# Pool gather loop of the second layer's sorted-edge stage: a small memset to a scratch tile after each indirect gather

A Trainium2 kernel in raw Bass, reviewed for correctness before it was run.

## The reference

~~~python
import numpy as np
import jax
import jax.numpy as jnp
def _softmax(x, axis=-1):
    return jax.nn.softmax(x, axis=axis)
def _gelu(x):
    return jax.nn.gelu(x, approximate=True)
def _silu(x):
    return jax.nn.silu(x)
def _sigmoid(x):
    return jax.nn.sigmoid(x)
def _layernorm(x, axis=-1, eps=1e-05):
    m = jnp.mean(x, axis=axis, keepdims=True)
    v = jnp.var(x, axis=axis, keepdims=True)
    return (x - m) / jnp.sqrt(v + eps)
def _scatter_add(tgt, idx, src, axis=0):
    return tgt.at[idx].add(src)
def _segment_sum(src, seg, n):
    return jax.ops.segment_sum(src, seg, n)
kernel_name = 'mk_gnn_resnorm_d2_gnn_r8_a703b8'
def setup_inputs(seed: int=0):
    np.random.seed(seed)
    _w = jnp.asarray
    def _rec_inputs():
        import jax
        import jax.numpy as jnp
        _gk = jax.random.key(seed)
        x = -1.686e-05 + 1 * jax.random.normal(jax.random.fold_in(_gk, 1), (6250, 160), jnp.float32)
        src = jax.random.randint(jax.random.fold_in(_gk, 2), (200000,), 0, 6250, jnp.int32)
        dst = jax.random.randint(jax.random.fold_in(_gk, 3), (200000,), 0, 6250, jnp.int32)
        _o = jnp.argsort(dst, stable=True)
        src = src[_o]
        dst = dst[_o]
        edge_attr_16 = -0.000191324 + 0.999809 * jax.random.normal(jax.random.fold_in(_gk, 12), (200000, 16), jnp.float32)
        edge_attr_32 = 0.000196303 + 1.00016 * jax.random.normal(jax.random.fold_in(_gk, 13), (200000, 32), jnp.float32)
        edge_attr_4 = 0.000126197 + 0.999763 * jax.random.normal(jax.random.fold_in(_gk, 14), (200000, 4), jnp.float32)
        node_vec1 = -0.00915711 + 0.999674 * jax.random.normal(jax.random.fold_in(_gk, 16), (6250, 1), jnp.float32)
        return (x, src, dst, edge_attr_16, edge_attr_32, edge_attr_4, node_vec1)
    x, src, dst, edge_attr_16, edge_attr_32, edge_attr_4, node_vec1 = _rec_inputs()
    def _L0_gnn_setup():
        import jax, jax.numpy as jnp
        import numpy as np
        MUL0_N, MUL1_N = (64, 32)
        MUL0_E, MUL1_E = (8, 8)
        MUL0_H, MUL1_H = (64, 32)
        N_NODES, N_EDGES = (6250, 100000)
        D_NODE = MUL0_N + 3 * MUL1_N
        D_EDGE = MUL0_E + 3 * MUL1_E
        D_HID = MUL0_H + 3 * MUL1_H
        def _split(x, mul0, mul1):
            s = x[..., :mul0]
            v = x[..., mul0:].reshape(x.shape[0], mul1, 3)
            return (s, v)
        def fctp_messages(x, e, W1, W2, W3, W4):
            xs, xv = _split(x, MUL0_N, MUL1_N)
            es, ev = _split(e, MUL0_E, MUL1_E)
            inv_sqrt2 = 1.0 / np.sqrt(2.0)
            s1 = jnp.einsum('ea,eb,abc->ec', xs, es, W1) * (1.0 / np.sqrt(MUL0_N * MUL0_E))
            s2 = jnp.einsum('eai,ebi,abc->ec', xv, ev, W2) * (1.0 / (np.sqrt(3.0) * np.sqrt(MUL1_N * MUL1_E)))
            out_s = (s1 + s2) * inv_sqrt2
            v1 = jnp.einsum('ea,ebi,abc->eci', xs, ev, W3) * (1.0 / np.sqrt(MUL0_N * MUL1_E))
            v2 = jnp.einsum('eai,eb,abc->eci', xv, es, W4) * (1.0 / np.sqrt(MUL1_N * MUL0_E))
            out_v = (v1 + v2) * inv_sqrt2
            return jnp.concatenate([out_s, out_v.reshape(out_v.shape[0], -1)], axis=-1)
        key = jax.random.key(seed)
        ks = jax.random.split(key, 12)
        node_features = jax.random.normal(ks[0], (N_NODES, D_NODE), dtype=jnp.float32)
        edge_index = jax.random.randint(ks[1], (2, N_EDGES), 0, N_NODES, dtype=jnp.int64)
        edge_attr_tensor = jax.random.normal(ks[2], (N_EDGES, D_EDGE), dtype=jnp.float32)
        node_attr_scalar_raw = jax.random.normal(ks[3], (N_NODES, 1), dtype=jnp.float32)
        W1 = jax.random.normal(ks[4], (MUL0_N, MUL0_E, MUL0_H), dtype=jnp.float32)
        W2 = jax.random.normal(ks[5], (MUL1_N, MUL1_E, MUL0_H), dtype=jnp.float32)
        W3 = jax.random.normal(ks[6], (MUL0_N, MUL1_E, MUL1_H), dtype=jnp.float32)
        W4 = jax.random.normal(ks[7], (MUL1_N, MUL0_E, MUL1_H), dtype=jnp.float32)
        Wm = jax.random.normal(ks[8], (D_HID, D_HID), dtype=jnp.float32) / np.sqrt(D_HID)
        bm = jnp.zeros((D_HID,), dtype=jnp.float32)
        Wu = jax.random.normal(ks[9], (D_NODE + D_HID, D_NODE), dtype=jnp.float32) / np.sqrt(D_NODE + D_HID)
        bu = jnp.zeros((D_NODE,), dtype=jnp.float32)
        return {'node_features': node_features, 'edge_index': edge_index, 'edge_attr_tensor': edge_attr_tensor, 'node_attr_scalar_raw': node_attr_scalar_raw, 'W1': W1, 'W2': W2, 'W3': W3, 'W4': W4, 'Wm': Wm, 'bm': bm, 'Wu': Wu, 'bu': bu}
    _L0_gnn_all = _L0_gnn_setup()
    _L0_gnn_in = {k: v for k, v in _L0_gnn_all.items() if k in ('W1', 'W2', 'W3', 'W4', 'Wm', 'bm', 'Wu', 'bu')}
    del _L0_gnn_all
    def _L1_gnn_setup():
        import jax, jax.numpy as jnp
        import numpy as np
        N = 2500
        E = 40000
        MUL0 = 64
        MUL1 = 32
        FC_IN = 16
        FC_H = 64
        WNUM = 192
        key = jax.random.key(seed)
        ks = jax.random.split(key, 16)
        return {'x': jax.random.normal(ks[0], (N, MUL0 + 3 * MUL1), jnp.float32), 'node_attr': jnp.ones((N, 1), jnp.float32), 'edge_scalars': jax.random.normal(ks[1], (E, FC_IN), jnp.float32), 'edge_attr_sh': jax.random.normal(ks[2], (E, 4), jnp.float32), 'edge_src': jax.random.randint(ks[3], (E,), 0, N), 'edge_dst': jax.random.randint(ks[4], (E,), 0, N), 'Wfc1': jax.random.normal(ks[5], (FC_IN, FC_H), jnp.float32), 'Wfc2': jax.random.normal(ks[6], (FC_H, WNUM), jnp.float32), 'Wsc0': jax.random.normal(ks[7], (MUL0, MUL0), jnp.float32), 'Wsc1': jax.random.normal(ks[8], (MUL1, MUL1), jnp.float32), 'Wl1_0': jax.random.normal(ks[9], (MUL0, MUL0), jnp.float32), 'Wl1_1': jax.random.normal(ks[10], (MUL1, MUL1), jnp.float32), 'Wl2_s': jax.random.normal(ks[11], (MUL0 + MUL1, MUL0), jnp.float32), 'Wl2_v': jax.random.normal(ks[12], (MUL0 + MUL1, MUL1), jnp.float32), 'Wa': 0.1 * jax.random.normal(ks[13], (MUL0 + MUL1, 1), jnp.float32)}
    _L1_gnn_all = _L1_gnn_setup()
    _L1_gnn_in = {k: v for k, v in _L1_gnn_all.items() if k in ('Wfc1', 'Wfc2', 'Wsc0', 'Wsc1', 'Wl1_0', 'Wl1_1', 'Wl2_s', 'Wl2_v', 'Wa')}
    del _L1_gnn_all
    return {'x': x, 'src': src, 'dst': dst, 'edge_attr_16': edge_attr_16, 'edge_attr_32': edge_attr_32, 'edge_attr_4': edge_attr_4, 'node_vec1': node_vec1, 'L0_gnn_W1': _L0_gnn_in['W1'], 'L0_gnn_W2': _L0_gnn_in['W2'], 'L0_gnn_W3': _L0_gnn_in['W3'], 'L0_gnn_W4': _L0_gnn_in['W4'], 'L0_gnn_Wm': _L0_gnn_in['Wm'], 'L0_gnn_bm': _L0_gnn_in['bm'], 'L0_gnn_Wu': _L0_gnn_in['Wu'], 'L0_gnn_bu': _L0_gnn_in['bu'], 'L1_gnn_Wfc1': _L1_gnn_in['Wfc1'], 'L1_gnn_Wfc2': _L1_gnn_in['Wfc2'], 'L1_gnn_Wsc0': _L1_gnn_in['Wsc0'], 'L1_gnn_Wsc1': _L1_gnn_in['Wsc1'], 'L1_gnn_Wl1_0': _L1_gnn_in['Wl1_0'], 'L1_gnn_Wl1_1': _L1_gnn_in['Wl1_1'], 'L1_gnn_Wl2_s': _L1_gnn_in['Wl2_s'], 'L1_gnn_Wl2_v': _L1_gnn_in['Wl2_v'], 'L1_gnn_Wa': _L1_gnn_in['Wa']}
def reference(x, src, dst, edge_attr_16, edge_attr_32, edge_attr_4, node_vec1, L0_gnn_W1, L0_gnn_W2, L0_gnn_W3, L0_gnn_W4, L0_gnn_Wm, L0_gnn_bm, L0_gnn_Wu, L0_gnn_bu, L1_gnn_Wfc1, L1_gnn_Wfc2, L1_gnn_Wsc0, L1_gnn_Wsc1, L1_gnn_Wl1_0, L1_gnn_Wl1_1, L1_gnn_Wl2_s, L1_gnn_Wl2_v, L1_gnn_Wa):
    import jax
    import jax.numpy as jnp
    def _L0_gnn_ref(node_features, edge_index, edge_attr_tensor, node_attr_scalar_raw, W1, W2, W3, W4, Wm, bm, Wu, bu):
        import jax, jax.numpy as jnp
        import numpy as np
        MUL0_N, MUL1_N = (64, 32)
        MUL0_E, MUL1_E = (8, 8)
        MUL0_H, MUL1_H = (64, 32)
        N_NODES, N_EDGES = (6250, 100000)
        D_NODE = MUL0_N + 3 * MUL1_N
        D_EDGE = MUL0_E + 3 * MUL1_E
        D_HID = MUL0_H + 3 * MUL1_H
        def _split(x, mul0, mul1):
            s = x[..., :mul0]
            v = x[..., mul0:].reshape(x.shape[0], mul1, 3)
            return (s, v)
        def fctp_messages(x, e, W1, W2, W3, W4):
            xs, xv = _split(x, MUL0_N, MUL1_N)
            es, ev = _split(e, MUL0_E, MUL1_E)
            inv_sqrt2 = 1.0 / np.sqrt(2.0)
            s1 = jnp.einsum('ea,eb,abc->ec', xs, es, W1) * (1.0 / np.sqrt(MUL0_N * MUL0_E))
            s2 = jnp.einsum('eai,ebi,abc->ec', xv, ev, W2) * (1.0 / (np.sqrt(3.0) * np.sqrt(MUL1_N * MUL1_E)))
            out_s = (s1 + s2) * inv_sqrt2
            v1 = jnp.einsum('ea,ebi,abc->eci', xs, ev, W3) * (1.0 / np.sqrt(MUL0_N * MUL1_E))
            v2 = jnp.einsum('eai,eb,abc->eci', xv, es, W4) * (1.0 / np.sqrt(MUL1_N * MUL0_E))
            out_v = (v1 + v2) * inv_sqrt2
            return jnp.concatenate([out_s, out_v.reshape(out_v.shape[0], -1)], axis=-1)
        row, col = (edge_index[0], edge_index[1])
        tp = fctp_messages(node_features[col], edge_attr_tensor, W1, W2, W3, W4)
        messages = tp @ Wm + bm
        agg = jax.ops.segment_sum(messages, row, num_segments=N_NODES)
        upd = jnp.concatenate([node_features, agg], axis=-1) @ Wu + bu
        return node_features + upd
    def _L1_gnn_ref(x, node_attr, edge_scalars, edge_attr_sh, edge_src, edge_dst, Wfc1, Wfc2, Wsc0, Wsc1, Wl1_0, Wl1_1, Wl2_s, Wl2_v, Wa):
        import jax, jax.numpy as jnp
        import numpy as np
        N = 2500
        E = 40000
        MUL0 = 64
        MUL1 = 32
        FC_IN = 16
        FC_H = 64
        WNUM = 192
        n = x.shape[0]
        x0 = x[:, :MUL0]
        x1 = x[:, MUL0:].reshape(n, MUL1, 3)
        a = node_attr
        h = jax.nn.silu(edge_scalars @ (Wfc1 / jnp.sqrt(jnp.float32(FC_IN))))
        w = h @ (Wfc2 / jnp.sqrt(jnp.float32(FC_H)))
        w0 = w[:, :64]
        w1 = w[:, 64:128]
        w2 = w[:, 128:160]
        w3 = w[:, 160:192]
        inv8 = 1.0 / jnp.sqrt(jnp.float32(MUL0))
        inv32 = 1.0 / jnp.sqrt(jnp.float32(MUL1))
        sc = jnp.concatenate([x0 @ Wsc0 * a * inv8, (jnp.einsum('num,uv->nvm', x1, Wsc1) * a[..., None] * inv32).reshape(n, 3 * MUL1)], axis=1)
        f0 = x0 @ Wl1_0 * a * inv8
        f1 = jnp.einsum('num,uv->nvm', x1, Wl1_1) * a[..., None] * inv32
        e0 = f0[edge_src]
        e1 = f1[edge_src]
        sh0 = edge_attr_sh[:, :1]
        sh1 = edge_attr_sh[:, 1:4]
        mid0 = w0 * e0 * sh0
        mid1 = w3 * jnp.einsum('eum,em->eu', e1, sh1) / jnp.sqrt(3.0)
        mid2 = w1[:, :, None] * e0[:, :, None] * sh1[:, None, :]
        mid3 = w2[:, :, None] * e1 * sh0[:, :, None]
        cnt = jnp.clip(jax.ops.segment_sum(jnp.ones(edge_dst.shape, x.dtype), edge_dst, num_segments=n), 1.0)
        def smean(v):
            s = jax.ops.segment_sum(v, edge_dst, num_segments=n)
            return s / cnt.reshape((n,) + (1,) * (v.ndim - 1))
        n0, n1 = (smean(mid0), smean(mid1))
        n2, n3 = (smean(mid2), smean(mid3))
        scal = jnp.concatenate([n0, n1], axis=1)
        vec = jnp.concatenate([n2, n3], axis=1)
        inv96 = 1.0 / jnp.sqrt(jnp.float32(MUL0 + MUL1))
        alpha = scal @ Wa * a * inv96
        out_s = scal @ Wl2_s * a * inv96
        out_v = jnp.einsum('num,uv->nvm', vec, Wl2_v) * a[..., None] * inv96
        conv = jnp.concatenate([out_s, out_v.reshape(n, 3 * MUL1)], axis=1)
        return sc + alpha * conv
    edge_index = jnp.stack([src, dst])
    x = _layernorm(x + _L0_gnn_ref(x, edge_index, edge_attr_32, node_vec1, L0_gnn_W1, L0_gnn_W2, L0_gnn_W3, L0_gnn_W4, L0_gnn_Wm, L0_gnn_bm, L0_gnn_Wu, L0_gnn_bu), axis=-1)
    x = _layernorm(x + _L1_gnn_ref(x, node_vec1, edge_attr_16, edge_attr_4, src, dst, L1_gnn_Wfc1, L1_gnn_Wfc2, L1_gnn_Wsc0, L1_gnn_Wsc1, L1_gnn_Wl1_0, L1_gnn_Wl1_1, L1_gnn_Wl2_s, L1_gnn_Wl2_v, L1_gnn_Wa), axis=-1)
    return x
_drawn_inputs = setup_inputs
def setup_inputs(seed=0):
    import zlib
    import numpy as np
    out = dict(_drawn_inputs(seed))
    spreads = {'L0_gnn_bm': (0.0, 0.1), 'L0_gnn_bu': (0.0, 0.38)}
    factors = {'edge_attr_16': 8.0,
     'edge_attr_4': 8.0,
     'L1_gnn_Wfc1': 8.0,
     'L1_gnn_Wfc2': 8.0,
     'L1_gnn_Wl1_0': 8.0,
     'L1_gnn_Wl1_1': 8.0,
     'L1_gnn_Wl2_s': 8.0,
     'L1_gnn_Wl2_v': 8.0,
     'L1_gnn_Wa': 8.0}
    for name, (base, spread) in spreads.items():
        noise = np.random.default_rng([zlib.crc32(name.encode()), seed]).standard_normal(out[name].shape)
        drawn = base * np.exp(spread * noise) if base else spread * noise
        out[name] = jnp.asarray(drawn.astype(out[name].dtype))
    for name, factor in factors.items():
        out[name] = (out[name] * factor).astype(out[name].dtype)
    return out
~~~

## The kernel before

This version passed the check below.

Parts that the change does not touch are left out, as marked.

~~~python
import concourse.bass as bass
from concourse import mybir
from contextlib import ExitStack, nullcontext
import numpy as np
fp32 = mybir.dt.float32
bf16 = mybir.dt.bfloat16
i32 = mybir.dt.int32
ALU = mybir.AluOpType
ACT = mybir.ActivationFunctionType
AX = mybir.AxisListType
P = 128
N_NODES = 6250
N_EDGES = 200000
GROUPS = 8
Q = GROUPS // 4
TILES = 1568
STEPS = TILES // GROUPS
SLOTS = P * TILES
NODE_TILES = 50
NODE_ROWS = NODE_TILES * P
PAD_NODE = NODE_ROWS - 1
ROUND = 32
HI, LO = 32, 64
LO_BITS = 6
SPAN = 8
VW = 8
EP = 16
EPOCHS = TILES // EP
BLOCKS = -(-TILES // P)
SRC_BUCKETS = -(-N_NODES // P)
GROUP_ROWS = 512
GROUP_UNROLL = 16
GROUP_ROUNDS = -(-((N_EDGES + SRC_BUCKETS * (GROUP_ROWS - 1)) // GROUP_ROWS) // GROUP_UNROLL)
GROUPS_MAX = GROUP_ROUNDS * GROUP_UNROLL
TRASH = GROUPS_MAX * GROUP_ROWS
MSG = 162
PAD_TILES = TILES - N_EDGES // P
SPANS = 7
SPANC = TILES // SPANS
SPAN_PAIRS = SPANC // (2 * EP)
UNITS = SRC_BUCKETS // SPAN_PAIRS
QUAD = 4
QUADS = TILES // QUAD
QUAD_EDGES = QUAD * P
LAST_QUAD = N_EDGES // QUAD_EDGES
NODE_BUCKETS = -(-N_NODES // 32)
NODES_OUT = -(-N_NODES // P)
DONE_LAG = 2
SLOTS_E = 16
# ... lines 50 to 62 left out
def alloc_rank(ctx, nc, g, banks, counts_only, stage="", beside=None):
    R = Rank()
    def sb(n, s, d=fp32):
        return ctx.enter_context(nc.sbuf_tensor(f"{stage}{g.name}_{n}", s, d))
    def sem(n):
        return nc.alloc_semaphore(name=f"{stage}{g.name}_{n}")
# ... lines 69 to 372 left out
def rank_constants(groupings):
    k = np.arange(P)
    gp, hi = k // 32, k % 32
    out = {
        "iota": np.tile(np.arange(P, dtype=np.float32), (P, 1)),
        "ident": np.eye(P, dtype=np.float32),
        "not_earlier": np.tile(-(k[:, None] >= k[None, :]).astype(np.float32), (1, Q)),
# ... lines 380 to 386 left out
    out["group_no"] = np.tile(np.arange(GROUPS_MAX, dtype=np.float32), (P, 1))
# ... lines 388 to 397 left out
CHUNK = 2 * GROUPS
CHUNKS = TILES // CHUNK
class Scatter:
    def __init__(self, ctx, nc, s_begun, name, width):
        self.name, self.width = name, width
        self.stage = ctx.enter_context(nc.sbuf_tensor(f"{name}_stage", [P, 2, CHUNK, width], fp32))
        self.place = ctx.enter_context(nc.sbuf_tensor(f"{name}_place", [P, 2, CHUNK], i32))
        self.s_in = [nc.alloc_semaphore(name=f"{name}_in{r}") for r in range(2)]
        self.s_out = [nc.alloc_semaphore(name=f"{name}_out{r}") for r in range(2)]
        self.s_begun = s_begun
        self.s_staged = nc.alloc_semaphore(name=f"{name}_staged")
# ... lines 409 to 442 left out
def load_rank_constants(nc, ctx, sem, A, ident, ident16, iota, first, stage="", needed=None):
    G0, G1 = A["groupings"]
    def sb(n, s, d=fp32):
        return ctx.enter_context(nc.sbuf_tensor(stage + n, s, d))
# ... lines 447 to 476 left out
def gnn_kernel(nc, A, out, scratch):
    D0 = 160
    NS, NV = 64, 32
    VG = 4
# ... lines 481 to 487 left out
    WIN = P
    rec0, rec1, f_tab, base_tab = scratch["rec0"], scratch["rec1"], scratch["f"], scratch["base"]
    outer = ExitStack()
    with outer:
        def sb_in(ctx, stage=""):
            return lambda n, s, d=fp32: ctx.enter_context(nc.sbuf_tensor(stage + n, s, d))
        def ps_in(ctx, stage=""):
            return lambda n, s, d=fp32: ctx.enter_context(nc.psum_tensor(stage + n, s, d))
        def sem_in(ctx, stage=""):
            return lambda n: ctx.enter_context(nc.semaphore(stage + n))
# ... lines 498 to 516 left out
        msgs = nc.dram_tensor("messages", (TRASH + PAD_TILES * P, MSG), fp32, kind="Internal").ap()
# ... lines 518 to 520 left out
        with nc.cleanup_on_exit(), ExitStack() as ctx:
            sb, ps = sb_in(ctx), ps_in(ctx)
            def sem(n):
                return nc.alloc_semaphore(name=n)
            C = load_rank_constants(nc, ctx, sem, A, ident, ident16, iota, True)
# ... lines 526 to 556 left out
            with ExitStack() as pro:
                sb, ps = sb_in(pro), ps_in(pro)
                FULL, REST = TILES // P, TILES % P
                COLS = BLOCKS * P
# ... lines 561 to 826 left out
            with ExitStack() as main:
# ... lines 828 to 847 left out
                BANKS = len(ps_m)
# ... lines 849 to 852 left out
                YEV = 12
# ... lines 854 to 862 left out
                QB, QR = QUADS // P, QUADS % P
# ... lines 864 to 868 left out
                S_, X_, Y_, Z_ = slice(NV, NV + NS), slice(0, NV), slice(NV + NS, P), slice(P, D0)
                BZ, BS, BX, BY = (slice(8 * b, 8 * b + 8) for b in range(4))
                with nc.Block(no_gpsimd_drain=True) as block:
# ... lines 872 to 920 left out
                    def _(dve):
# ... lines 922 to 1049 left out
                        FIRST_UNITS = (UNITS + 1) // 2
# ... lines 1051 to 1137 left out
                    def _(pe):
# ... lines 1139 to 1148 left out
                        XS, XX, XY, XZ = slice(0, 64), slice(64, 96), slice(96, 128), slice(0, 32)
# ... lines 1150 to 1220 left out
        REST = 64 + NV + 1
# ... lines 1222 to 1232 left out
        with nc.cleanup_on_exit(), ExitStack() as ctx:
            sb, ps = sb_in(ctx), ps_in(ctx)
            def sem(n):
                return nc.alloc_semaphore(name=n)
            RINGZ, BANKSZ, AHEADZ = 8, 4, 3
            SET = 4
            SETS = -(-NODE_TILES // SET)
            MIDDLE = SETS // 2
            WEIGHTS1 = 16 * 17
            PER = GROUP_ROWS // P
# ... lines 1243 to 1255 left out
            with nc.Block() as block:
# ... lines 1257 to 1264 left out
                def _(sp):
# ... lines 1266 to 1271 left out
                    WU, WMT = A["Wu"], A["WmT"]
# ... lines 1273 to 1371 left out
        with nc.cleanup_on_exit(), ExitStack() as ctx:
            sb, ps = sb_in(ctx, "any_"), ps_in(ctx, "any_")
            def sem(n):
                return nc.alloc_semaphore(name="any_" + n)
            C = load_rank_constants(nc, ctx, sem, A, ident, ident16, iota, False, "any_", edges_out_of_order)
# ... lines 1377 to 1416 left out
        with nc.cleanup_on_exit(), ExitStack() as ctx:
            sb, ps = sb_in(ctx, "z_"), ps_in(ctx, "z_")
            def sem(n):
                return nc.alloc_semaphore(name="z_" + n)
            RING = 2 * GPB0
            CX, CS, CY, CZ = 0, NV, NV + NS, P
# ... lines 1423 to 1453 left out
            HALF = 2 * VG * 16
# ... lines 1455 to 1463 left out
            FREE = {"z": RING, "za": 2, "zb": 2, "o_ps": 2, "o": 1, "win": 1, "acc": 2}
# ... lines 1465 to 1471 left out
            with nc.Block() as block:
                @block.sync
                def _(sp):
                    with sp.If(edges_out_of_order(sp) > 0):
# ... lines 1476 to 1485 left out
                        XS, XX, XY = slice(0, 64), slice(64, 96), slice(96, 128)
# ... lines 1487 to 1699 left out
        with ExitStack() as ctx:
            sb, ps, sem = sb_in(ctx, "n_"), ps_in(ctx, "n_"), sem_in(ctx, "n_")
            XB, FB, TB = 6, 4, 2
            BEHIND = 12
            ENDS = (2, 6, 14, 30, NODE_TILES)
# ... lines 1705 to 1721 left out
            PARTS = [slice(lo * P, hi * P) for lo, hi in zip((0,) + ENDS, ENDS)]
# ... lines 1723 to 1766 left out
                            dve.wait_ge(s_var, i - 1)
                        nc.vector.bn_stats(stats[:, i % 2, :], ps_u[i % 3][:, 0:D0]).then_inc(s_bn, 1)
                        dve.wait_ge(s_bn, i + 1)
                        if i >= 3:
                            dve.wait_ge(s_x1, i - 2)
                        nc.vector.bn_aggr(mean_var[:, i % 3, :], stats[:, i % 2, :]).then_inc(s_var, 1)
                    def normalise(i):
                        dve.wait_ge(s_std, i + 1)
                        if i >= 2:
                            dve.wait_ge(s_x1, i - 1)
                        nc.vector.reciprocal(rstd[:, i % 2, :], std[:, i % 2, :]).then_inc(s_rstd, 1)
                        dve.wait_ge(s_rstd, i + 1)
                        if i >= XB:
                            dve.wait_ge(s_base1, i - XB + 1)
                            dve.wait_ge(s_t, i - XB + 1)
                        nc.vector.tensor_scalar(x1[:, i % XB, :], ps_u[i % 3][:, 0:D0], mean_var[:, i % 3, 0:1], rstd[:, i % 2, :], ALU.subtract, ALU.mult).then_inc(s_x1, 1)
                    for i in range(NODE_TILES):
                        moments(i)
                        if i:
                            normalise(i - 1)
                    normalise(NODE_TILES - 1)
                @block.scalar
                def _(act):
                    def deviation(i):
                        act.wait_ge(s_var, i + 1)
                        if i >= 2:
                            act.wait_ge(s_rstd, i - 1)
                        nc.scalar.activation(std[:, i % 2, :], mean_var[:, i % 3, 1:2], ACT.Sqrt, bias=eps[:, :]).then_inc(s_std, 1)
                    def transposed(i):
                        act.wait_ge(s_t, i + 1)
                        if i >= TB:
                            act.wait_ge(s_fs_ps, i - TB + 1)
                        nc.scalar.copy(x1t[:, i % TB, :, :], ps_t[i % TB][:, 0:2 * P].rearrange("p (a n) -> p a n", a=2)).then_inc(s_x1t, 1)
                    def scaled(i):
                        act.wait_ge(s_fs_ps, i + 1)
                        if i >= FB:
                            act.wait_ge(s_st[i % FB], 32 * (i // FB))
                        nc.scalar.activation(out_fs[:, i % FB, :, :], ps_fs[i % TB][:, 0:2 * D0].rearrange("p (c d) -> p c d", c=2), ACT.Copy,
                                             scale=vec[:, i:i + 1]).then_inc(s_fs, 1)
                    for i in range(NODE_TILES + 3):
                        if i < NODE_TILES:
                            deviation(i)
                        if 0 <= i - 2 < NODE_TILES:
                            transposed(i - 2)
                        if 0 <= i - 3:
                            scaled(i - 3)
                @block.tensor
                def _(pe):
                    pe.wait_ge(s_wc, 2)
                    pe.wait_ge(s_scaled, 4)
                    def update(i):
                        if i >= 3:
                            pe.wait_ge(s_x1, i - 2)
                        c = sum(i >= end for end in ENDS)
                        if i == 0 or i in ENDS:
                            pe.wait_ge(s_xt[c], 32)
                            pe.wait_ge(s_one, c + 1)
                        pe.wait_ge(s_sum, i + 1)
                        nc.tensor.matmul(ps_u[i % 3][:, 0:D0], acc_a[:, cols(i)], wc_a[:, :], start=True, stop=False)
                        nc.tensor.matmul(ps_u[i % 3][:, 0:D0], xt_a[:, cols(i)], wu0_a[:, :], start=False, stop=False)
                        nc.tensor.matmul(ps_u[i % 3][:, 0:D0], rest[:, cols(i)], w_rest[:, :], start=False, stop=True).then_inc(s_u, 1)
                    def transposes(i):
                        if i >= TB:
                            pe.wait_ge(s_x1t, i - TB + 1)
                        pe.wait_ge(s_x1, i + 1)
                        nc.tensor.transpose(ps_t[i % TB][:, 0:P], x1[:, i % XB, 0:P], ident[:, :])
                        nc.tensor.transpose(ps_t[i % TB][:, P:2 * P], x1[:, i % XB, NV:D0], ident[:, :]).then_inc(s_t, 1)
                    def products(i):
                        if i >= TB:
                            pe.wait_ge(s_fs, i - TB + 1)
                        pe.wait_ge(s_x1t, i + 1)
                        both = ps_fs[i % TB][:, 0:2 * D0].rearrange("p (c d) -> p c d", c=2)
                        nc.tensor.matmul(both[:, :, 0:P], x1t[:, i % TB, 0, :], wn_a[:, :, :], start=True, stop=True)
                        nc.tensor.matmul(both[:, :, P:D0], x1t[:, i % TB, 1, :], wn_b[:, :, :], start=True, stop=True).then_inc(s_fs_ps, 1)
                    for i in range(NODE_TILES + 3):
                        if i < NODE_TILES:
                            update(i)
                        if 0 <= i - 2 < NODE_TILES:
                            transposes(i - 2)
                        if 0 <= i - 3:
                            products(i - 3)
        acc_ctx.close()
        with ExitStack() as ctx:
            sb, ps, sem = sb_in(ctx, "q_"), ps_in(ctx, "q_"), sem_in(ctx, "q_")
            AHEAD, BATCH = 4, 2 * QUAD
            RING = 2 * AHEAD
            PAIRS = BATCH // 2
            BATCHES = TILES // BATCH
            ROUNDS = BATCHES // AHEAD
            CX, CY, CZ, C0, CB0, CBZ = range(6)
            OUT = D0 + 2
            MORE = P - NV - 1
            wfc1 = sb("wfc1", [P, PAIRS, P])
            wfc2 = sb("wfc2", [P, 192])
            wl2 = sb("wl2", [P, 6, OUT])
            factor2 = sb("factor2", [P, 6])
            in_last = sb("in_last", [P, 1])
            tile_slot = sb("tile_slot", [1, NODES_OUT], i32)
            counted = sb("counted", [P, 3], bf16)
            zero = sb("zero", [P, 1])
            a16 = sb("a16", [P, AHEAD, 2, QUAD * 16])
            a4 = sb("a4", [P, AHEAD, 2, QUAD * 4])
            index = sb("index", [P, AHEAD, BATCH], i32)
            fg = sb("fg", [P, RING, QUAD, D0])
            onehot = sb("onehot", [P, AHEAD, BATCH, 32], bf16)
            onehot_sh = sb("onehot_sh", [P, AHEAD, BATCH, 4, 32])
            scal_t = sb("scal_t", [P, 2, P])
            hot_sum = sb("hot_sum", [P, AHEAD, 2, 32], bf16)
            hidden = sb("hidden", [P, 2, PAIRS, P])
            prod = sb("prod", [P, 2, BATCH, 2, D0])
            sums = sb("sums", [P, SLOTS_E + 1, W1_])
            full = sb("full", [P, 4, W1_])
            ta = sb("ta", [P, 4, 4, 32])
            tb = sb("tb", [P, 2, 4, 32])
            base = sb("base", [P, D0])
            made = sb("made", [P, OUT])
            gate = sb("gate", [P, 4])
            y = sb("y", [P, D0])
            stats = sb("stats", [P, 6])
            mean_var = sb("mean_var", [P, 2])
            std = sb("std", [P, 1])
            rstd = sb("rstd", [P, 1])
            x2 = sb("x2", [P, D0])
            last_full = sb("last_full", [P, 4, W1_])
            last_ta = sb("last_ta", [P, 4, 4, 32])
            last_tb = sb("last_tb", [P, 2, 4, 32])
            last_base = sb("last_base", [P, D0])
            last_made = sb("last_made", [P, OUT])
            last_gate = sb("last_gate", [P, 4])
            last_y = sb("last_y", [P, D0])
            last_x2 = sb("last_x2", [P, D0])
            last_small = sb("last_small", [P, 10])
            ps_h = ps("ps_h", [P, 512])
            ps_f = ps("ps_f", [P, 512])
            ps_w = ps("ps_w", [P, 2, 2, 2, 256])
            ps_m = ps("ps_m", [P, 2, 512])
            LATE = 3
            s_zero, s_w, s_prep, s_scaled, s_cnt, s_clean = (sem(n) for n in ("zero", "w", "prep", "scaled", "cnt", "clean"))
            s_a16 = [sem(f"a16_{h}") for h in range(AHEAD)]
            s_a4 = [sem(f"a4_{h}") for h in range(AHEAD)]
            s_fg = [sem(f"fg{i}") for i in range(RING)]
            s_index, s_hot, s_hsum, s_oh = sem("index"), sem("hot"), sem("hsum"), sem("oh")
            s_scal_t, s_hid, s_step = (sem(n) for n in ("scal_t", "hid", "step"))
            s_msg, s_add = sem("msg"), sem("add")
            s_full, s_clear, s_fc, s_fr = (sem(n) for n in ("full", "clear", "fc", "fr"))
            s_gate, s_y, s_bn, s_var, s_std, s_rstd, s_x2 = (sem(n) for n in ("gate", "y", "bn", "var", "std", "rstd", "x2"))
            s_base, s_out, s_last_base = sem("base"), sem("out"), sem("last_base")
            WEIGHTS = 16 * (10 + 15 + 3)
            numbers = iota[:, 0:32]
            last_banks = [ps_f[:, :], ps_h[:, :]] + [ps_w[:, 0, half, :, :].rearrange("p b w -> p (b w)") for half in range(2)]
            def place_of(v):
                return v % 2 * 2 + v // 2
            def stepped(engine, j):
                engine.wait_ge(s_step, j + 2)
            def reached(engine, semaphore, value):
                if not isinstance(value, int) or value > 0:
                    engine.wait_ge(semaphore, value)
            with nc.Block() as block:
                @block.sync
                def _(sp):
                    of16 = A["edge_attr_16"].rearrange("p t w -> (p t) w").rearrange("(j p v) w -> p j (v w)", p=P, v=QUAD)
                    of4 = A["edge_attr_4"].rearrange("p t w -> (p t) w").rearrange("(j p v) w -> p j (v w)", p=P, v=QUAD)
                    def load_scalars(t, h):
                        k = t * AHEAD + h
                        reached(sp, s_scal_t, k - AHEAD + 1)
                        sp.dma_start(a16[:, h, :, :], of16[:, bass.ds(k * 2, 2), :]).then_inc(s_a16[h], 16)
                    def load_harmonics(t, h):
                        k = t * AHEAD + h
                        reached(sp, s_oh, k - AHEAD + 1)
                        sp.dma_start(a4[:, h, :, :], of4[:, bass.ds(k * 2, 2), :]).then_inc(s_a4[h], 16)
                    def load_base(i):
                        reached(sp, s_y, i)
                        sp.dma_start(base[:, :], base_tab[bass.ds(i * P, P), :]).then_inc(s_base, 16)
                    def store(i):
                        sp.wait_ge(s_x2, i + 1)
                        sp.dma_start(out[bass.ds(i * P, P), :], x2[:, :]).then_inc(s_out, 16)
                    for h in range(AHEAD):
                        load_scalars(0, h)
                        load_harmonics(0, h)
                    sp.wait_ge(s_zero, 2)
                    for v in range(BATCH):
                        sp.dma_start(wfc1[16 * v:16 * v + 16, v // 2, v % 2 * 64:v % 2 * 64 + 64], A["Wfc1"]).then_inc(s_w, 16)
                    for v in range(2):
                        sp.dma_start(wfc2[64 * v:64 * v + 64, :], A["Wfc2"]).then_inc(s_w, 16)
                    sp.dma_start(in_last[:, :], A["in_last"]).then_inc(s_w, 16)
                    sp.dma_start(tile_slot[:, :], A["tile_slot"]).then_inc(s_w, 16)
                    S_, V_, A_ = A["Wl2_s"], A["Wl2_v"], A["Wa"]
                    al = D0
                    pieces = [(wl2[0:64, C0, 0:64], S_[0:64, :]), (wl2[0:64, C0, al:al + 1], A_[0:64, :]),
                              (wl2[64:96, C0, 64:96], V_[64:96, :]), (wl2[96:128, C0, 96:128], V_[64:96, :]),
                              (wl2[0:64, CX, 64:96], V_[0:64, :]), (wl2[64:96, CX, 0:64], S_[64:96, :]), (wl2[64:96, CX, al:al + 1], A_[64:96, :]),
                              (wl2[0:64, CY, 96:128], V_[0:64, :]), (wl2[96:128, CY, 0:64], S_[64:96, :]), (wl2[96:128, CY, al:al + 1], A_[64:96, :]),
                              (wl2[0:64, CZ, 128:160], V_[0:64, :]),
                              (wl2[MORE:MORE + NV, CB0, 128:160], V_[64:96, :]), (wl2[P - 1:P, CB0, al + 1:al + 2], A["ident"][0:1, 0:1]),
                              (wl2[MORE:MORE + NV, CBZ, 0:64], S_[64:96, :]), (wl2[MORE:MORE + NV, CBZ, al:al + 1], A_[64:96, :]),
                              (factor2[:, :], A["factor2"])]
                    for tile, dram in pieces:
                        sp.dma_start(tile, dram).then_inc(s_w, 16)
                    def iteration(t, tile=None, stored=None, ahead=True):
                        for h in range(AHEAD):
                            if ahead:
                                load_scalars(t + 1, h)
                                load_harmonics(t + 1, h)
                            if h == 2 and stored is not None:
                                store(stored)
                            if h == 2 and tile is not None:
                                load_base(tile)
                    iteration(0)
                    iteration(1)
                    iteration(2, 0)
                    with sp.Fori(3, ROUNDS - 1) as t:
                        iteration(t, t - DONE_LAG, t - DONE_LAG - 1)
                    iteration(ROUNDS - 1, ROUNDS - 3, ROUNDS - 4, ahead=False)
                    load_base(ROUNDS - 2)
                    sp.dma_start(last_base[:, :], base_tab[bass.ds((ROUNDS - 1) * P, P), :]).then_inc(s_last_base, 16)
                    store(ROUNDS - 3)
                    store(ROUNDS - 2)
                    sp.wait_ge(s_x2, ROUNDS)
                    sp.dma_start(out[bass.ds((ROUNDS - 1) * P, P), :], last_x2[:, :]).then_inc(s_out, 16)
                    sp.wait_ge(s_out, 16 * NODES_OUT)
                @block.gpsimd
                def _(pool):
                    def gather(t, i):
                        n = t * RING + i
                        reached(pool, s_msg, n - RING + 1)
                        if i % 2 == 0:
                            pool.wait_ge(s_index, t * AHEAD + i // 2 + 1)
                        if not isinstance(n, int) or n >= 3:
                            stepped(pool, n - 3)
                        pool.sem_inc(s_begun, 1)
                        for v in range(QUAD):
                            nc.gpsimd.indirect_dma_start(out=fg[:, i, place_of(v), :], out_offset=None, in_=f_tab,
                                                         in_offset=bass.IndirectOffsetOnAxis(ap=index[:, i // 2, i % 2 * QUAD + v:i % 2 * QUAD + v + 1], axis=0)).then_inc(s_fg[i], 16)
                    for i in range(RING):
                        gather(0, i)
                    with pool.Fori(1, ROUNDS) as t:
                        for i in range(RING):
                            gather(t, i)
                @block.vector
                def _(dve):
                    nc.vector.memset(wfc1[:, :, :], 0.0).then_inc(s_zero, 1)
                    nc.vector.memset(wl2[:, :, :], 0.0).then_inc(s_zero, 1)
                    nc.vector.memset(sums[:, :, :], 0.0).then_inc(s_prep, 1)
                    nc.vector.memset(counted[:, 0:1], 1.0).then_inc(s_prep, 1)
                    nc.vector.memset(counted[:, 2:3], 0.0).then_inc(s_prep, 1)
                    nc.vector.memset(zero[:, :], 0.0).then_inc(s_prep, 1)
                    nc.vector.memset(ps_m[:, :, :], 0.0).then_inc(s_clean, 1)
                    def onehots(t, h):
                        k = t * AHEAD + h
                        dve.sem_inc(s_begun, 1)
                        oh = onehot[:, h, :, :]
                        nc.vector.tensor_tensor(oh, numbers.unsqueeze(1).broadcast_to([P, BATCH, 32]),
                                                dst_q[:, bass.ds(k * 2, 2), :].rearrange("p j v -> p (j v)").unsqueeze(2).broadcast_to([P, BATCH, 32]),
                                                ALU.is_equal).then_inc(s_hot, 1)
                        dve.wait_ge(s_hot, k + 1)
                        with nc.allow_low_precision("sums of four zeros and ones are exact"):
                            nc.vector.tensor_reduce(hot_sum[:, h, :, :], oh.rearrange("p (g v) m -> p g m v", v=QUAD), AX.X, ALU.add).then_inc(s_hsum, 1)
                        dve.wait_ge(s_a4[h], (t + 1) * 16)
                        nc.vector.tensor_tensor(onehot_sh[:, h, :, :, :], oh.unsqueeze(2).broadcast_to([P, BATCH, 4, 32]),
                                                a4[:, h, :, :].rearrange("p g (v c) -> p (g v) c", c=4).unsqueeze(3).broadcast_to([P, BATCH, 4, 32]),
                                                ALU.mult).then_inc(s_oh, 1)
                    def scalars(t, h):
                        k = t * AHEAD + h
                        if not isinstance(k, int) or k >= 2:
                            dve.wait_ge(s_step, 1 if isinstance(k, int) and k == 2 else k * 2 - 4)
                        dve.wait_ge(s_a16[h], (t + 1) * 16)
                        nc.vector.transpose(scal_t[:, h % 2, :], a16[:, h, :, :].rearrange("p g w -> p (g w)")).then_inc(s_scal_t, 1)
                    def message(t, h, g):
                        i, k = h * 2 + g, t * AHEAD + h
                        dve.wait_ge(s_fg[i], (t + 1) * (16 * QUAD))
                        w = ps_w[:, g, :, :, :].rearrange("p v b w -> p (v b) w")
                        at = slice(g * QUAD, (g + 1) * QUAD)
                        for part, c in enumerate((0, 64)):
                            nc.vector.tensor_tensor(prod[:, h % 2, at, part, 0:NS], w[:, :, c:c + NS], fg[:, i, :, 0:NS], ALU.mult)
                        for part, c in enumerate((128, 160)):
                            last = nc.vector.tensor_tensor(prod[:, h % 2, at, part, NS:D0].rearrange("p v (i u) -> p v i u", u=NV),
                                                           w[:, :, c:c + NV].unsqueeze(2).broadcast_to([P, QUAD, 3, NV]),
                                                           fg[:, i, :, NS:D0].rearrange("p v (i u) -> p v i u", u=NV), ALU.mult)
                        last.then_inc(s_msg, 1)
                    def add(j, g):
                        slots = [dve.value_load(slot_q[0:1, c, bass.ds(j, 1)], min_val=0, max_val=SLOTS_E) for c in range(2)]
                        dve.sem_inc(s_begun, 1)
                        for c in range(2):
                            reached(dve, s_add, j * 2 + c)
                            if c == 0:
                                dve.sem_inc(s_begun, 1)
                            at = sums[:, bass.ds(slots[c], 1), :].rearrange("p o w -> p (o w)")
                            nc.vector.scalar_tensor_tensor(at, ps_m[:, g, 0:W1_], split_q[:, c, bass.ds(j, 1)], at, ALU.mult, ALU.add).then_inc(s_add, 1)
                    def clear(i):
                        slot = dve.value_load(tile_slot[0:1, bass.ds(i, 1)], min_val=0, max_val=SLOTS_E - 4)
                        dve.wait_ge(s_full, i + 1)
                        dve.sem_inc(s_begun, 1)
                        nc.vector.tensor_copy(sums[:, bass.ds(slot, 4), :].rearrange("p b w -> p (b w)"), zero[:, :].broadcast_to([P, 4 * W1_])).then_inc(s_clear, 1)
                        dve.wait_ge(s_clear, i + 1)
                    def finish(i, made=made, gate=gate, base=base, y=y, stats=stats, mean_var=mean_var):
                        dve.wait_ge(s_fr, i + 1)
                        nc.vector.tensor_scalar(gate[:, 0:1], made[:, D0 + 1:D0 + 2], 1.0, None, ALU.max).then_inc(s_gate, 1)
                        dve.wait_ge(s_gate, i * 4 + 1)
                        nc.vector.reciprocal(gate[:, 1:2], gate[:, 0:1]).then_inc(s_gate, 1)
                        dve.wait_ge(s_gate, i * 4 + 2)
                        nc.vector.tensor_scalar(gate[:, 2:3], gate[:, 1:2], vec[:, bass.ds(i, 1)], None, ALU.mult).then_inc(s_gate, 1)
                        dve.wait_ge(s_gate, i * 4 + 3)
                        nc.vector.tensor_scalar(gate[:, 3:4], made[:, D0:D0 + 1], gate[:, 2:3], gate[:, 2:3], ALU.mult, ALU.mult).then_inc(s_gate, 1)
                        dve.wait_ge(s_gate, i * 4 + 4)
                        if isinstance(i, int) and i == ROUNDS - 1:
                            dve.wait_ge(s_last_base, 16)
                        else:
                            dve.wait_ge(s_base, (i + 1) * 16)
                        nc.vector.scalar_tensor_tensor(y[:, :], made[:, 0:D0], gate[:, 3:4], base[:, :], ALU.mult, ALU.add).then_inc(s_y, 1)
                        dve.wait_ge(s_y, i + 1)
                        nc.vector.bn_stats(stats[:, :], y[:, :]).then_inc(s_bn, 1)
                        dve.wait_ge(s_w, WEIGHTS)
                        dve.wait_ge(s_bn, i + 1)
                        nc.vector.bn_aggr(mean_var[:, :], stats[:, :]).then_inc(s_var, 1)
                    def normalise(i, y=y, mean_var=mean_var, std=std, rstd=rstd, x2=x2):
                        dve.wait_ge(s_std, i + 1)
                        nc.vector.reciprocal(rstd[:, :], std[:, :]).then_inc(s_rstd, 1)
                        if not (isinstance(i, int) and i == ROUNDS - 1):
                            reached(dve, s_out, i * 16)
                        dve.wait_ge(s_rstd, i + 1)
                        nc.vector.tensor_scalar(x2[:, :], y[:, :], mean_var[:, 0:1], rstd[:, :], ALU.subtract, ALU.mult).then_inc(s_x2, 1)
                    def iteration(t, tile=None, before=None, last=False):
                        for h in range(AHEAD):
                            k = t * AHEAD + h
                            if not (last and h >= AHEAD - 2):
                                scalars(t + (h + 2) // AHEAD, (h + 2) % AHEAD)
                            for g in range(2):
                                j = k * 2 + g
                                stepped(dve, j)
                                if not isinstance(j, int) or j >= LATE:
                                    add(j - LATE, 1 - g)
                                message(t, h, g)
                            if not (last and h == AHEAD - 1):
                                onehots(t + (h + 1) // AHEAD, (h + 1) % AHEAD)
                            if h == 1 and tile is not None:
                                clear(tile)
                            if h == 1 and before is not None:
                                normalise(before)
                            if h == 3 and tile is not None:
                                finish(tile)
                    scalars(0, 0)
                    scalars(0, 1)
                    onehots(0, 0)
                    dve.wait_ge(s_w, WEIGHTS)
                    nc.vector.tensor_tensor(wl2[:, :, :], wl2[:, :, :], factor2[:, :].unsqueeze(2).broadcast_to([P, 6, OUT]), ALU.mult).then_inc(s_scaled, 1)
                    nc.vector.tensor_copy(counted[:, 1:2], in_last[:, :]).then_inc(s_cnt, 1)
                    dve.wait_ge(s_prep, 4)
                    iteration(0)
                    iteration(1)
                    iteration(2, 0)
                    with dve.Fori(3, ROUNDS - 1) as t:
                        iteration(t, t - DONE_LAG, t - DONE_LAG - 1)
                    iteration(ROUNDS - 1, ROUNDS - 3, ROUNDS - 4, last=True)
                    for j in range(2 * BATCHES, 2 * BATCHES + LATE):
                        stepped(dve, j)
                        add(j - LATE, 1 - j % 2)
                    normalise(ROUNDS - 3)
                    finish(ROUNDS - 2)
                    finish(ROUNDS - 1, last_made, last_gate, last_base, last_y, last_small[:, 0:6], last_small[:, 6:8])
                    normalise(ROUNDS - 2)
                    normalise(ROUNDS - 1, last_y, last_small[:, 6:8], last_small[:, 8:9], last_small[:, 9:10], last_x2)
                @block.scalar
                def _(act):
# ... lines 2130 to 2185 left out
                    ENDS = 2 * BATCHES + LATE
# ... lines 2187 to 2289 left out
        with ExitStack() as ctx:
            sb, ps, sem = sb_in(ctx, "e_"), ps_in(ctx, "e_"), sem_in(ctx, "e_")
            AHEAD = 4
            RING = AHEAD * GPB1
            PAIRS = BATCH1 // 2
# ... lines 2295 to 2317 left out
            LOADED = 16 * BATCH1
# ... lines 2319 to 2327 left out
            STORED = 16 * GPB1
            SP_VISITS, ACT_VISITS = range(0, 6), range(6, BATCH1)
# ... lines 2330 to 2594 left out
        with ExitStack() as ctx:
            sb, ps, sem = sb_in(ctx, "f_"), ps_in(ctx, "f_"), sem_in(ctx, "f_")
            CX, CY, CZ, C0, CB0, CBZ = range(6)
            OUT = D0 + 2
            BUCKETS = NODE_TILES * P // G1.width
# ... lines 2600 to 2604 left out
            AHEAD = 4
# ... lines 2606 to 2619 left out
            WEIGHTS = 16 * 16
# ... lines 2621 to 2628 left out
            MORE = P - NV - 1
# ... lines 2630 to 2645 left out
            with nc.Block() as block:
                @block.sync
                def _(sp):
                    with sp.If(edges_out_of_order(sp) > 0):
                        sp.dma_start(first_visit[:, :], scratch["tables1"]["vb"][0:BUCKETS + 1].rearrange("(o b) -> o b", o=1)).then_inc(s_first, 16)
                        sp.wait_ge(s_zero, 1)
                        S_, V_, A_ = A["Wl2_s"], A["Wl2_v"], A["Wa"]
# ... lines 2653 to 2794 left out
def kernel(**inputs):
# ... lines 2796 to 2845 left out
    for n, v in arrays.items():
        v = np.ascontiguousarray(v)
        given["in_" + n] = v
        A[n] = nc.dram_tensor("in_" + n, v.shape, my.dt.from_np(v.dtype), kind="ExternalInput").ap()
    def scratch(n, shape, dt=f32):
        return nc.dram_tensor(n, shape, dt, kind="Internal").ap()
# ... lines 2852 to 2854 left out
    S = {"rec0": scratch("rec0", (SLOTS, 34)), "rec1": scratch("rec1", (SLOTS, 22)), "f": scratch("f", (NODE_ROWS, 160)),
         "base": scratch("base", (NODE_ROWS, 160)), "sums": scratch("sums", (G1.visits, P, 161)), "tables0": tables(G0), "tables1": tables(G1)}
    out = nc.dram_tensor("out", (NODE_ROWS, 160), f32, kind="ExternalOutput").ap()
# ... lines 2858 to 2864 left out
~~~

## The change

The Pool queue issues four indirect gathers per ring slot, and those gathers fetch node feature rows for the message products. The change puts a short Pool memset of a scratch tile, `spacer`, after each gather so that successive gathers are spaced out on that queue. The scratch tile feeds nothing, so the stage's results should stay as they were while the gather pacing changes.

~~~diff
--- before.py
+++ after.py
@@ -1892,8 +1892,9 @@
             last_tb = sb("last_tb", [P, 2, 4, 32])
             last_base = sb("last_base", [P, D0])
             last_made = sb("last_made", [P, OUT])
             last_gate = sb("last_gate", [P, 4])
+            spacer = sb("spacer", [P, P])
             last_y = sb("last_y", [P, D0])
             last_x2 = sb("last_x2", [P, D0])
             last_small = sb("last_small", [P, 10])
             ps_h = ps("ps_h", [P, 512])
@@ -1996,8 +1997,9 @@
                         pool.sem_inc(s_begun, 1)
                         for v in range(QUAD):
                             nc.gpsimd.indirect_dma_start(out=fg[:, i, place_of(v), :], out_offset=None, in_=f_tab,
                                                          in_offset=bass.IndirectOffsetOnAxis(ap=index[:, i // 2, i % 2 * QUAD + v:i % 2 * QUAD + v + 1], axis=0)).then_inc(s_fg[i], 16)
+                            nc.gpsimd.memset(spacer[:, :], 0.0)
                     for i in range(RING):
                         gather(0, i)
                     with pool.Fori(1, ROUNDS) as t:
                         for i in range(RING):
~~~

## The check

The check is the build for the chip, then a run in the instruction-level simulator with its race detector on. The run must end, and the outputs must be finite and agree with the reference within bounds. The ways it can end:

A. it passes
B. a data race: two accesses to the same memory (SBUF, PSUM or DRAM) that nothing orders, a PSUM bank conflict among them
C. a semaphore race: a wait that different increments can meet, or an increment or clear that is not ordered with a wait and can change what the wait sees
D. deadlock or hang: instructions wait on each other for ever, whether the build finds the cycle, the simulator stops, or the run times out
E. NaN or inf turns up in an output or on the way
F. wrong values: finite, but they differ from the reference by more than the check allows
G. a read of memory that was never written or still holds another tile's data, or an access out of bounds
H. the build refuses the kernel: no space, an operand or instruction that the hardware rules do not allow, or a check of the builder such as low-precision accumulation
I. the chip stops the program with an error

## The review, before the run

The change adds one SBUF tensor, `spacer = sb("spacer", [P, P])`, and one instruction, `nc.gpsimd.memset(spacer[:, :], 0.0)`, inside `for v in range(QUAD)` of `gather`. Nothing else in the data flow moves.

**Space.** `spacer` takes 128 x 4 = 512 bytes per partition. The largest tensors of the `q_` stage are `fg` 20480, `prod` 20480, `onehot_sh` 16384 and `sums` about 10.9 KB. The whole stage sums to about 100 KiB. The Trainium skill's SBUF page gives about 208 KiB usable per partition on trn2. The long-lived tensors declared in lines not shown would have to exceed 100 KiB for this to fail. `last_y`, `last_x2` and `last_small` shift by 512 bytes, which keeps their alignment.

**Legality.** A GpSimd memset of an SBUF fp32 tile is ordinary. There is no PSUM operand, no register-held address and no dtype question.

**Semaphores.** The memset carries no `then_inc`, so no count changes. Each slot still gets four gathers of 16, and `message` waits for `(t + 1) * (16 * QUAD)`, which is 64 per trip. The ring guard `reached(pool, s_msg, n - RING + 1)` still precedes the first gather of a slot. No new increment can satisfy an old wait.

**Deadlock.** The memset waits on nothing. It only delays Pool, by 1568 short instructions in total (49 rounds x 8 slots x 4). DVE waits on `s_fg`, and Pool waits on `s_msg`, `s_index` and `s_step` of earlier work, so a slower Pool does not close a cycle. Run time grows little.

**Reuse across stages.** `spacer` lies over bytes that the `n_` stage used and that the `e_` stage will use. The block is `nc.Block()` without `no_gpsimd_drain=True`, so Pool should be drained at its end. The last memset, which has no semaphore, should therefore finish before `e_` starts. At the front, `spacer` relies on the same stage boundary as the tensors around it.

**Gather operands.** The memset touches neither `index` nor `fg`. Each gather still reads its index column after the wait on `s_index` and writes its own `place_of(v)` slice.

**Uninitialised reads and numerics.** No instruction reads `spacer`. Every output is computed from the same operands as before.

**Least trusted place: `spacer` against itself.** Successive memsets write the same 64 KiB, 32 per ring round, with no wait between those of one `gather`. The only order is Pool's program order. A detector that demands a completion wait between any two overlapping accesses would report a write-write race at the second memset, in `gather(0, 0)`.

The case against such a report has three parts.
- Both writes come from one engine's queue, and each covers all partitions in the same layout.
- The Trainium skill's GPSIMD page says that each core serves its own 16 partitions and starts the next instruction after finishing its share. The hazard it describes is a read of partitions that another core wrote. Here every core overwrites only bytes it wrote itself, and there is no reader.
- The code already relies on in-order completion within an engine. In `message` only `last` increments `s_msg`, although three earlier DVE products must also have landed.

The case for a report is that the existing code waits wherever DVE reuses its own results. Examples are `dve.wait_ge(s_clear, i + 1)` and the ring wait before `bn_stats` in the `n_` stage. The first guards a read after a write. The `n_` ring waits look redundant under in-order completion, so they prove little. None of the visible lines shows an accepted unsynchronised overwrite on Pool, DVE or ACT, so this suspicion is only mostly closed.

Chances: A 62%, B 31%, C 1%, D 1%, E 0.5%, F 1%, G 1%, H 2%, I 0.5%.

Forecast: A

## The result

The version failed with a data race.

~~~text
RaceCondition: Single-core race (core 0)
WRITE(q_spacer) without proper synchronization with prior op WRITE(q_spacer) which is Pool instruction #1690, but this WRITE is only synchronized with Pool instructions through #1688.
Prior Instruction I-14246 :  PL Memset out=[dt.float32@q_spacer_set:[[128, 128], [1, 128]]] mode=Const constant=0 
Current Instruction I-14250 :  PL Memset out=[dt.float32@q_spacer_set:[[128, 128], [1, 128]]] mode=Const constant=0 
~~~

## The repair

A later version passed the same check. Against the failing version:

~~~diff
--- before.py
+++ after.py
@@ -1887,27 +1887,27 @@
             std = sb("std", [P, 1])
             rstd = sb("rstd", [P, 1])
             x2 = sb("x2", [P, D0])
             last_full = sb("last_full", [P, 4, W1_])
             last_ta = sb("last_ta", [P, 4, 4, 32])
             last_tb = sb("last_tb", [P, 2, 4, 32])
             last_base = sb("last_base", [P, D0])
             last_made = sb("last_made", [P, OUT])
             last_gate = sb("last_gate", [P, 4])
-            spacer = sb("spacer", [P, P])
             last_y = sb("last_y", [P, D0])
             last_x2 = sb("last_x2", [P, D0])
             last_small = sb("last_small", [P, 10])
             ps_h = ps("ps_h", [P, 512])
             ps_f = ps("ps_f", [P, 512])
             ps_w = ps("ps_w", [P, 2, 2, 2, 256])
             ps_m = ps("ps_m", [P, 2, 512])
             LATE = 3
+            SPACING = 1750
             s_zero, s_w, s_prep, s_scaled, s_cnt, s_clean = (sem(n) for n in ("zero", "w", "prep", "scaled", "cnt", "clean"))
             s_a16 = [sem(f"a16_{h}") for h in range(AHEAD)]
             s_a4 = [sem(f"a4_{h}") for h in range(AHEAD)]
             s_fg = [sem(f"fg{i}") for i in range(RING)]
             s_index, s_hot, s_hsum, s_oh = sem("index"), sem("hot"), sem("hsum"), sem("oh")
             s_scal_t, s_hid, s_step = (sem(n) for n in ("scal_t", "hid", "step"))
             s_msg, s_add = sem("msg"), sem("add")
             s_full, s_clear, s_fc, s_fr = (sem(n) for n in ("full", "clear", "fc", "fr"))
             s_gate, s_y, s_bn, s_var, s_std, s_rstd, s_x2 = (sem(n) for n in ("gate", "y", "bn", "var", "std", "rstd", "x2"))
@@ -1992,19 +1992,19 @@
                         reached(pool, s_msg, n - RING + 1)
                         if i % 2 == 0:
                             pool.wait_ge(s_index, t * AHEAD + i // 2 + 1)
                         if not isinstance(n, int) or n >= 3:
                             stepped(pool, n - 3)
                         pool.sem_inc(s_begun, 1)
                         for v in range(QUAD):
                             nc.gpsimd.indirect_dma_start(out=fg[:, i, place_of(v), :], out_offset=None, in_=f_tab,
                                                          in_offset=bass.IndirectOffsetOnAxis(ap=index[:, i // 2, i % 2 * QUAD + v:i % 2 * QUAD + v + 1], axis=0)).then_inc(s_fg[i], 16)
-                            nc.gpsimd.memset(spacer[:, :], 0.0)
+                            pool.nop(cycle_cnt=SPACING)
                     for i in range(RING):
                         gather(0, i)
                     with pool.Fori(1, ROUNDS) as t:
                         for i in range(RING):
                             gather(t, i)
                 @block.vector
                 def _(dve):
                     nc.vector.memset(wfc1[:, :, :], 0.0).then_inc(s_zero, 1)
                     nc.vector.memset(wl2[:, :, :], 0.0).then_inc(s_zero, 1)
~~~

## Which parts matter

Each of these was run through the same check:

- only the part of the repair at lines 1905 to 1905 (from `s_zero, s_w, s_prep, s_scaled, s_cnt, s_clean = (sem(n) for n in ("zer`) of the failing version: failed with a data race, as before
- the repair without its part at lines 1896 to 1896 (from `spacer = sb("spacer", [P, P])`) of the failing version: passed the check

## Why

**The fault.** The one added instruction, `nc.gpsimd.memset(spacer[:, :], 0.0)`, writes the whole of a single-buffered tile, `spacer = sb("spacer", [P, P])`. It sits inside `for v in range(QUAD)`, so one `gather` call writes the same bytes four times, and one pass over the ring of eight slots writes them 32 times.

The memset carries no `then_inc`, and no wait stands between one memset and the next within a `gather`. Take `gather(0, 0)`. The order on Pool is the wait on `s_index`, then `pool.sem_inc(s_begun, 1)`, then gather, memset, gather, memset and so on. The gathers increment `s_fg[i]`, but Pool never waits on `s_fg` in this stage. The second memset therefore has only program order behind the first.

The waits at the head of a later `gather` cannot acknowledge a memset by its own increment either, because the memset increments nothing.

**How the message arises.** The detector did not take Pool's program order as synchronisation between these two writes. It records the prior memset as Pool instruction #1690 and finds the current one "only synchronized with Pool instructions through #1688". Both operands are the full tile, `[[128, 128], [1, 128]]`, so they overlap completely, and a WRITE against a WRITE is reported. No reader is involved, because nothing reads `spacer`.

**The repair.** It has three parts:

- The memset line becomes `pool.nop(cycle_cnt=SPACING)`.
- `SPACING = 1750` is defined.
- The `spacer` declaration is removed.

The runs of parts separate them. Adding only `SPACING = 1750` fails with the same data race, so the constant does nothing while the memset stays. Keeping the declaration and applying the rest passes, so removing `spacer` is tidying and the allocation was never the fault.

What remains is the replacement of the memset, together with the constant it needs. The nop names no memory operand, so there is no write left to order. This is a cure rather than a silencing: the racing access is gone, and the Pool stream still holds a delay after every gather.

**What the evidence does not settle.**

- The message does not say which values of `i` and `v` the two memsets belong to, nor what Pool instruction #1688 is.
- Deleting the memset alone would leave the version that passed plus an unused tile, so it should also remove the race (not run in that form).
- Giving the memset a semaphore increment and having Pool wait on it before the next memset should satisfy the detector too, at the cost of a semaphore and a counted wait (not run).
- Separate tiles for the four `v` would only move the overlap to the next `gather`, whose waits the memset does not feed (not run).
- Whether 1750 cycles paces the gathers as the memset did is not shown.

## On a chip

Harm on a chip is unlikely: every memset writes the same 0.0 to the same bytes, and no instruction reads `spacer`, so any order of landing leaves the same result. This rests on the code. The Trainium skill's GPSIMD page agrees, since each core serves its own 16 partitions and finishes its share before starting the next instruction. No chip run is shown.

## The review in hindsight

The review named the right instruction and the kind of report: "a write-write race at the second memset, in `gather(0, 0)`". The message does not show whether it was that pair. The review then forecast A, with B at 31%.

The step that went wrong was answering a question about the detector with an argument about the hardware. That Pool's cores overwrite only their own bytes shows that the result is harmless. It does not show that the check accepts the order.

The supporting precedent was also mismatched. "The code already relies on in-order completion within an engine" cites `message`, where only `last` increments `s_msg`. Those four products write disjoint columns of `prod`, halves `part` 0 and 1 and ranges `0:NS` and `NS:D0`. They never overwrite one another, so they are no example of an unsynchronised overwrite.

The waits dismissed with "The `n_` ring waits look redundant under in-order completion, so they prove little" gave no example of an unsynchronised overwrite either. In `moments`, DVE waits on `s_var`, raised by its own `bn_aggr`, before `bn_stats` reuses `stats[:, i % 2, :]`. That is a wait of one engine on itself before an overwrite, in code that passed the check. With no accepted counterexample found, as the review itself says, B should have led.

## What to carry to other kernels

When an instruction is added for timing alone, list what it writes. A scratch tile that nothing reads can still race with itself if a loop writes it again. This race detector did not accept Pool's program order as ordering between two overlapping writes, so for two such writes of one engine other than the Tensor engine look for an explicit drain between them, or a semaphore wait that cannot be met until the first write has completed, and do not treat harmlessness on the chip as an answer. A delay that touches no memory, such as the `nop` with a cycle count here, adds no memory access that would need ordering.
